# A change to a kernel

A Trainium2 kernel in raw Bass. Each change is traced through the code before it is run; then its result is given, and at the end why.

## The inputs

From the reference program:

~~~python
kernel_name = 'mk_flamingo_gated_d4_seqx_r4_766c80'
~~~

The reference program's inputs, by name, type and shape:

~~~text
x: float32 [4, 512, 512]
ctx_1024: float32 [4, 512, 256]
fside_BxSx2_0: float32 [4, 512, 2]
g_xattn: float32 [4]
g_ffn: float32 [4]
L0_xattn_Wq: float32 [512, 512]
L0_xattn_bq: float32 [512]
L0_xattn_Wk: float32 [256, 512]
L0_xattn_bk: float32 [512]
L0_xattn_Wv: float32 [256, 512]
L0_xattn_bv: float32 [512]
L0_xattn_Wkv_dca: float32 [256, 1024]
L0_xattn_bkv_dca: float32 [1024]
L0_xattn_qn_w: float32 [32]
L0_xattn_qn_b: float32 [32]
L0_xattn_kn_w: float32 [32]
L0_xattn_kn_b: float32 [32]
L0_xattn_kn_dca_w: float32 [32]
L0_xattn_kn_dca_b: float32 [32]
L0_xattn_Wo: float32 [512, 512]
L0_xattn_bo: float32 [512]
L0_ffn_up_weight: float32 [2048, 512]
L0_ffn_down_weight: float32 [512, 2048]
L0_ffn_up_scale: float32 [2048]
L0_ffn_down_scale: float32 [512]
L0_ffn_output_scale: float32 [1]
L1_xattn_Wq: float32 [128, 256]
L1_xattn_bq: float32 [128]
L1_xattn_Wk: float32 [128, 256]
L1_xattn_bk: float32 [128]
L1_ffn_weight: int8 [512, 512]
L1_ffn_w_scale: float32 [512, 1]
L1_ffn_bias: float32 [512]
L2_xattn_in_proj_w: float32 [512, 256]
L2_xattn_conv_w: float32 [512, 4]
L2_xattn_conv_b: float32 [512]
L2_xattn_x_proj_w: float32 [48, 512]
L2_xattn_dt_proj_w: float32 [512, 16]
L2_xattn_dt_proj_b: float32 [512]
L2_xattn_A_log: float32 [512, 16]
L2_xattn_D: float32 [512]
L2_ffn_gate_w: float32 [8, 512]
L2_ffn_w_gate: float32 [8, 512, 352]
L2_ffn_w_up: float32 [8, 512, 352]
L2_ffn_w_down: float32 [8, 352, 512]
L3_xattn_Wq: float32 [512, 512]
L3_xattn_Wkv: float32 [256, 1024]
L3_xattn_Wout: float32 [512, 512]
L3_xattn_bout: float32 [512]
L3_ffn_Wsh_up: float32 [2, 512, 256]
L3_ffn_Wsh_down: float32 [2, 256, 512]
L3_ffn_Wrt_up: float32 [16, 512, 256]
L3_ffn_Wrt_down: float32 [16, 256, 512]
L3_ffn_W_router: float32 [512, 16]
~~~

## The kernel

This version passes the check below. Parts that the changes do not touch are left out, as marked.

~~~python
from contextlib import ExitStack
import numpy as np
import concourse.bass as bass
from concourse import mybir
F32 = mybir.dt.float32
F16 = mybir.dt.float16
I8 = mybir.dt.int8
I32 = mybir.dt.int32
U32 = mybir.dt.uint32
ACT = mybir.ActivationFunctionType
ALU = mybir.AluOpType
AX = mybir.AxisListType
P = 128
B, S, D, C = 4, 512, 512, 256
T = B * S
NT = T // P
TPB = S // P
# ... lines 18 to 24 left out
    def __init__(self, engine, sem, base=0):
        self.engine, self.sem, self.base, self.n = engine, sem, base, 0
# ... lines 27 to 30 left out
class Env:
# ... lines 32 to 34 left out
    def sem(self, name):
        self.names += 1
        handle = self.live.enter_context(self.nc.semaphore(f"{name}_{self.names}"))
        self.sems.append(handle)
        return handle
# ... lines 40 to 59 left out
def tiles_of(nc, ctx, tag):
    def sb(name, shape, dt=F32):
        return ctx.enter_context(nc.sbuf_tensor(f"{tag}_{name}", shape, dt))
    def ps(name, shape, dt=F32):
        return ctx.enter_context(nc.psum_tensor(f"{tag}_{name}", shape, dt))
# ... lines 65 to 69 left out
def setup_block(nc, env):
# ... lines 71 to 79 left out
    with ExitStack() as ctx:
# ... lines 81 to 104 left out
        def _(act):
# ... lines 106 to 108 left out
            nc.scalar.activation(env.ctx_hi[:], ctx32[:], ACT.Copy, scale=SC).then_inc(hi_done, 1)
# ... lines 110 to 121 left out
        last = nc.vector.bn_aggr(out=agg[:, t, :], in_=env.stats[:, t, :])
# ... lines 123 to 125 left out
def norm_block(nc, env, y_hi, y_lo, rows=None, fresh=False):
    NY = 4
    with ExitStack() as ctx:
        env.count += 1
        sb, ps = tiles_of(nc, ctx, f"ln{env.count}")
# ... lines 131 to 139 left out
        def _(sp):
            if rows is not None:
                for t in range(NT):
                    sp.wait_ge(y_ready, t + 1)
                    sp.dma_start(rows[t * P:(t + 1) * P, :], y[:, t % NY, :]).then_inc(row_out[t % NY], 16)
# ... lines 145 to 195 left out
def router_block(nc, env, y_hi, y_lo, w_router, n_exp, coef, routing, th, down_scale, renorm, shared):
    gates, slot, step_expert, step_token = routing
    NS = step_expert.shape[1]
    with ExitStack() as ctx:
        env.count += 1
        sb, ps = tiles_of(nc, ctx, f"rt{env.count}")
        sem = env.sem
# ... lines 203 to 209 left out
        both, tri, ones = sb("both", [P, NT, n_exp], F16), sb("tri", [P, P], F16), sb("ones", [P, P], F16)
        before, where = sb("before", [P, NT, n_exp]), sb("where", [P, NT, n_exp])
# ... lines 212 to 233 left out
        def _(pool):
# ... lines 235 to 238 left out
            nc.gpsimd.memset(ones[:], 1.0).then_inc(tri_done, 1)
# ... lines 240 to 244 left out
        def _(act):
            act.wait_ge(w_in, 16)
            nc.scalar.activation(w_hi[:], w32[:], ACT.Copy, scale=SW).then_inc(hi_done, 1)
# ... lines 248 to 350 left out
def experts_block(nc, env, y_hi, y_lo, w_up, w_down, kind, n_exp, inner, coef):
# ... lines 352 to 359 left out
    with ExitStack() as ctx:
        env.count += 1
        sb, ps = tiles_of(nc, ctx, f"ex{env.count}")
# ... lines 363 to 422 left out
        def _(act):
            def split_hi(e, w, reuse):
# ... lines 425 to 428 left out
                for s, d in zip(src, dst):
                    if binary:
                        nc.scalar.activation(d, s, ACT.Sign).then_inc(w_hi, 1)
                    else:
                        nc.scalar.activation(d, s, ACT.Copy, scale=SW).then_inc(w_hi, 1)
# ... lines 434 to 591 left out
def routed_block(nc, env, rows, slots_out, w_up, w_down, kind, inner, routing, final):
# ... lines 593 to 604 left out
    with ExitStack() as ctx:
        env.count += 1
        sb, ps = tiles_of(nc, ctx, f"mo{env.count}")
# ... lines 608 to 620 left out
        sem = env.sem
# ... lines 622 to 761 left out
        def _(act):
            def y_high(s, w, reuse):
# ... lines 764 to 766 left out
                nc.scalar.activation(y16[0][:, w, :, :], pT[:], ACT.Copy,
                                     scale=SY).then_inc(yh_done, 1)
            def up_high(s, w, j, reuse):
# ... lines 770 to 772 left out
                nc.scalar.activation(up16[0][:, w, j, :, :], up32[:, w, j, :, :], ACT.Copy, scale=SW).then_inc(up_hi, 1)
            def down_high(s, w, reuse):
# ... lines 775 to 777 left out
                for a, b in zip(down_pieces(dn16[0], w), down_pieces(dn32, w)):
                    nc.scalar.activation(a, b, ACT.Copy, scale=SW).then_inc(dn_hi, 1)
            def chunk(s, w, c, first, early):
# ... lines 781 to 791 left out
                nc.scalar.activation(mid16[0][0:n, w, c, :], mid[0:n, q, :], ACT.Copy, scale=smid).then_inc(hi_done, 1)
            def results(s, w):
                act.wait_ge(stored[w], 8 * turns(s, w))
                for h in range(HS):
                    act.wait_ge(dn_done, HS * s + h + 1)
                    nc.scalar.activation(o32[:, w, h, :], po[h][:], ACT.Copy).then_inc(o_done, 1)
# ... lines 798 to 814 left out
            for t in range(NT):
                act.wait_ge(back_in[t % NBK], 32 * (t // NBK + 1))
                nc.scalar.activation(back[:, t % NBK, 0, :], back[:, t % NBK, 0, :], ACT.Copy, scale=gates[:, t, 0:1]
# ... lines 818 to 871 left out
def layer_ffn(nc, env, index):
    ins = env.ins
    with ExitStack() as ctx:
# ... lines 875 to 877 left out
        rows = nc.dram_tensor(f"normalised{index}", (T, D), F32, kind="Internal").ap()
        norm_block(nc, env, y_hi, y_lo, rows, fresh=index == 2)
# ... lines 880 to 883 left out
        def keep(name, shape, dt):
            return ctx.enter_context(nc.sbuf_tensor(f"{name}{env.count}", shape, dt))
# ... lines 886 to 888 left out
        slots_out = nc.dram_tensor(f"slot_results{index}", (NS * SLOTS, D), F32, kind="Internal").ap()
        router = ins["gate_w_t"] if index == 2 else ins["W_router"]
        router_block(nc, env, y_hi, y_lo, router, n_exp, coef, routing, th, 1.0 / (smid * SW), index == 2, shared)
        if index == 2:
            routed_block(nc, env, rows, slots_out, [ins["w_gate"], ins["w_up"]], ins["w_down"], "silu", 352, routing, False)
        else:
            experts_block(nc, env, y_hi, y_lo, [ins["exp_up"]], ins["exp_down"], "gelu", shared, 256, coef)
            routed_block(nc, env, rows, slots_out, [ins["exp_up"]], ins["exp_down"], "gelu", 256, routing, True)
def attention_weights_block(nc, env, w, rope):
    H, HD = (32, 16) if rope else (16, 32)
# ... lines 899 to 904 left out
    with ExitStack() as ctx:
# ... lines 906 to 909 left out
        rows = sb("rows", [w["nb"], D])
# ... lines 911 to 913 left out
        sem = env.sem
# ... lines 915 to 927 left out
        def _(sp):
            for key, name, kk in jobs:
                sp.dma_start(stage[key][:], ins[name].rearrange("(k p) n -> p k n", p=P)).then_inc(w_in[key], 16)
            for i, name in enumerate(w["bias"]):
                sp.dma_start(rows[i:i + 1, :], ins[name].rearrange("(a n) -> a n", a=1)).then_inc(rows_in, 16)
# ... lines 933 to 948 left out
        def _(pool):
# ... lines 950 to 974 left out
            if not rope:
# ... lines 976 to 982 left out
                for i, src in enumerate((env.ctx_hi, env.ctx_lo)):
                    v = src[:].rearrange("p k (b s) -> p k b s", s=S)
                    for k in range(KC):
                        g.tensor_copy(w["cm"][:, i, k, :, 0:TAIL], v[:, k, :, S - P:S - P + TAIL])
                        last = g.tensor_copy(w["cd"][:, i, k, :, TAIL:P], v[:, k, :, S - P + TAIL:S])
# ... lines 988 to 996 left out
        def _(act):
            def high(key):
# ... lines 999 to 1002 left out
                nc.scalar.activation(w[key][0][:], stage[key][:], ACT.Copy, scale=SW).then_inc(hi_done[key], 1)
            high("v")
            act.wait_ge(bias_ready, 1)
            nc.scalar.activation(rhi[:], rows[:], ACT.Copy, scale=SW).then_inc(bias_hi, 1)
# ... lines 1007 to 1019 left out
        def _(dve):
# ... lines 1021 to 1024 left out
            if not rope:
                r3 = rows[0:3, :].rearrange("p (h d) -> p h d", d=HD)
# ... lines 1027 to 1049 left out
            v.scalar_tensor_tensor(out=rlo[:], in0=rows[:], scalar=SW, in1=rhi[:], op0=ALU.mult,
                                   op1=ALU.subtract).then_inc(bias_lo, 1)
            dve.wait_ge(root_done, 1)
            ch.link(v.reciprocal(rstd[:], rstd[:]))
# ... lines 1054 to 1102 left out
        last = nc.tensor.matmul(out, row, bias, start=(n == 0), stop=(n == total - 1))
# ... lines 1104 to 1110 left out
def attention_project_block(nc, env, w, rope):
    H, HD = (32, 16) if rope else (16, 32)
    SK = 2048 // H
    NCH = 2048 // P
    with ExitStack() as ctx:
        env.count += 1
        sb, ps = tiles_of(nc, ctx, f"ap{env.count}")
# ... lines 1118 to 1124 left out
        pt = ps("t", [P, KD, P])
        pk, pq, pv = ps("k", [P, 2, D]), ps("q", [P, 2, D]), ps("v", [P, D])
        pst = ps("st", [P, 2, D])[:].bitcast(F16).rearrange("p b (c q) -> p (b c) q", q=P)
        stk, stq = w["stk"], w["stq"]
        slot, before, used = [], [], {}
        for t in range(NT):
            s = 2 if not rope and t % TPB == TPB - 1 else t % 2
            slot.append(s)
            before.append(used.get(s))
            used[s] = t
        sem = env.sem
# ... lines 1136 to 1269 left out
        def _(act):
            def square(done, out, mm, src, t, scale):
                act.wait_ge(mm, t + 1)
                if t:
                    act.wait_ge(ssk_done if src is pk else ssq_done, t)
                nc.scalar.activation(out[:, 0, :], src[:, t % 2, :], ACT.Square, scale=scale).then_inc(done, 1)
            def roots(done, ss, sums, t, eps, scale):
                act.wait_ge(sums, t + 1)
                nc.scalar.activation(ss[:], ss[:], ACT.Sqrt, bias=eps[:, :], scale=1.0 / (HD * scale * scale)
                                     ).then_inc(done, 1)
            def high_k(t):
                act.wait_ge(k_fin, t + 1)
                if before[t] is not None:
# ... lines 1283 to 1285 left out
                nc.scalar.activation(dst, src, ACT.Copy).then_inc(k_hi, 1)
            def high_q(t):
# ... lines 1288 to 1292 left out
                nc.scalar.activation(dst, src, ACT.Copy).then_inc(q_hi, 1)
            def copy_k(t):
# ... lines 1295 to 1297 left out
                nc.scalar.activation(kto[:, t % 2], pst, ACT.Copy).then_inc(k_ev, 1)
            def y_high(t):
# ... lines 1300 to 1302 left out
                nc.scalar.activation(y_h[:, t % 2], pt[:], ACT.Copy, scale=SY).then_inc(yh_done, 1)
            y_high(0)
            for t in range(NT):
# ... lines 1306 to 1308 left out
                else:
# ... lines 1310 to 1312 left out
                    nc.scalar.activation(vf[:, t % 2, :], pv[:], ACT.Copy, scale=1.0 / (SC * SW)).then_inc(v_read, 1)
# ... lines 1314 to 1355 left out
        def _(dve):
# ... lines 1357 to 1378 left out
            def sums(squares, done, ss, f2, t):
                dve.wait_ge(squares, t + 1)
                v.tensor_reduce(ss[:], heads(f2[:, 0, :]), AX.X, ALU.add).then_inc(done, 1)
            def scaled(rt, ss, src, f, t, read, lows):
                dve.wait_ge(rt, t + 1)
                ch.link(v.reciprocal(ss[:], ss[:]))
# ... lines 1385 to 1408 left out
            for t in range(NT):
# ... lines 1410 to 1414 left out
                else:
                    sums(sqk, ssk_done, ssk, k2, t)
                    values(t)
                    scaled(rtk, ssk, pk, kf, t, k_read, k_lo)
                    sums(sqq, ssq_done, ssq, q2, t)
# ... lines 1420 to 1429 left out
def attention_core_block(nc, env, w, rope):
    H, HD = (32, 16) if rope else (16, 32)
    VC, GH, NP = 32, 4, 2
    NG = H // GH
    MAIN = S if rope else S - 16
    SQK, SM = 64.0, 256.0
    SCALE = float(HD) ** -0.5
    NOUT = 1 if rope else 2
    NR = GH * NOUT
    PTB = 4 if rope else 6
    UPG, NMG = TPB * NP, GH * TPB
# ... lines 1441 to 1447 stand in the diff
        sb, ps = tiles_of(nc, ctx, f"ac{env.count}")
        KT, QT = w["KT"] + [sb("KT1", [P, TPB, 16, P], F16)], w["QT"] + [sb("QT1", [P, 16, S], F16)]
        if rope:
            Vc = w["Vc"]
            V = [sb(f"V{i}", [P, TPB, H, VC]) for i in range(2)]
        else:
            V = [w["Vc"][:].rearrange("p j (h d) -> p j h d", d=HD),
                 sb("Vc1", [P, TPB, D])[:].rearrange("p j (h d) -> p j h d", d=HD)]
            Vd = [w["Vdc"][:].rearrange("p (h d) -> p h d", d=HD), sb("Vdc1", [P, D])[:].rearrange("p (h d) -> p h d", d=HD)]
            ones, which = sb("ones", [P, VC]), sb("which", [P, VC])
            psum3 = sb("psum3", [P, NP, 2, S])
            tmp = sb("tmp", [P, TPB, GH, HD])
        PT = sb("PT", [P, PTB, 2, S])
        oT = sb("oT", [P, 1 if rope else 3, S])
        A = sb("A", [P, TPB, D])
        nmax, mx = sb("nmax", [P, 2, TPB, GH, NOUT]), sb("mx", [P, 2, TPB, NR], F16)
        mrow = sb("mrow", [NR, 2, S], F16)
# ... lines 1465 to 1471 stand in the diff
        v_in = [env.dma_sem("v_in0"), env.dma_sem("v_in1")]
        v_ready, row_in, a_out = sem("v_ready"), [sem("row_in0"), sem("row_in1")], sem("a_out")
# ... lines 1474 to 1479 stand in the diff
        p_added = sem("p_added")
        const_done = sem("core_consts")
        block = ctx.enter_context(nc.Block())
        def of_maximum(m):
            g, r = divmod(m, NMG)
            pair, r = divmod(r, 2 * TPB)
            j, i = divmod(r, 2)
            return g, j, 2 * pair + i
        def of_unit(n):
            g, u = divmod(n, UPG)
            return g, u // NP, u % NP
        def maxima_of(n):
            return range(AHEAD + 2 * n, min(TM, AHEAD + 2 * n + 2))
        def loads(b):
            return (b + 1) // 2 if b % 2 else b // 2
        at_rows = {g * UPG - LEAD: g for g in range(1, TG)}
        ring, use = {}, []
        for m in range(AHEAD):
            use.append(("max", m))
# ... lines 1499 to 1517 stand in the diff
        @block.sync
        def _(sp):
            whole = a_done if rope else a_sum
            for g in range(TG):
                b = g // NG
                sp.wait_ge(rows_ev, g + 1)
                for i in range(2):
# ... lines 1525 to 1528 left out
                if g % NG == 1 and b:
                    sp.wait_ge(whole, b * NG)
                    sp.dma_start(w["a_d"][b - 1], A[:]).then_inc(a_out, 16)
            sp.wait_ge(whole, B * NG)
# ... lines 1533 to 1535 left out
        def _(pool):
# ... lines 1537 to 1544 left out
            def load_values(b):
# ... lines 1546 to 1548 left out
                else:
                    g.dma_start(V[b % 2], src).then_inc(v_in[b % 2], 16)
                    g.dma_start(Vd[b % 2], w["vd_d"][b].rearrange("p (h d) -> p h d", d=HD)).then_inc(v_in[b % 2], 16)
            def spread(b):
                if b:
                    pool.wait_ge(v_in[0], 16 * b)
                if b >= 2:
                    pool.wait_ge(pv_done, (b - 1) * UB)
# ... lines 1557 to 1565 left out
            def partial_sums(G, kt):
                for p in range(NP):
                    n = G * UPG + kt * NP + p
                    pool.wait_ge(exp_done, n + 1)
                    if kt == 1:
                        if G:
                            pool.wait_ge(sum_mm, G)
                        first = PT[:, (n - NP) % PTB]
                    else:
                        pool.wait_ge(p_added, G * 2 * NP + p + 1)
                        first = psum3[:, p]
                    g.tensor_tensor(psum3[:, p], first, PT[:, n % PTB], ALU.add).then_inc(p_added, 1)
            def combine(G):
                pool.wait_ge(b_done, G + 1)
                c0 = G % NG * GH * HD
                av = A[:, :, c0:c0 + GH * HD].rearrange("p j (h d) -> p j h d", d=HD)
# ... lines 1582 to 1599 left out
            else:
                load_values(1)
                g.memset(ones[:], 0.0)
                ch.link(g.memset(which[:], 0.0))
                g.memset(ones[:, 0:1], 1.0)
                ch.link(g.tensor_copy(which[:, 0:2], w["mask"][:]))
                g.sem_inc(const_done, 1)
                output_weights()
                for G in range(TG):
                    b = G // NG
                    if G % NG == 0 and b and b + 1 < B:
                        pool.wait_ge(sT_done, b * UB)
                        pool.wait_ge(pv_done, b * UB)
                        load(b + 1)
                        load_values(b + 1)
                    partial_sums(G, 1)
                    partial_sums(G, 2)
                    if G:
                        combine(G - 1)
                combine(TG - 1)
# ... lines 1620 to 1631 stand in the diff
                if m % (NG * NMG) == 0 and b:
                    pe.wait_ge(kq_in[b % 2], 16 * (1 + TPB) * loads(b))
                slot, previous = ring["max", m]
                reader_of(previous)
                c, base, n = chunk(g, i)
                nc.tensor.matmul(psM[:, slot, :], QT[b % 2][base:base + n, c, j * P:(j + 1) * P], KT[b % 2][base:base + n, :, c, :],
                                 start=True, stop=True).then_inc(s_done, 1)
            def more(n):
                for m in maxima_of(n):
                    scores(m)
            def maxima_rows(g):
                pe.wait_ge(m_ready, g + 1)
                slot, previous = ring["rows", g]
                reader_of(previous)
                out = psM[:, slot, :].bitcast(F16)
# ... lines 1647 to 1649 left out
            def scores_t(n):
                if n >= TU:
                    return
                g, kt, p = of_unit(n)
                b = g // NG
                if n % UPG == 0:
                    pe.wait_ge(row_in[g % 2], 32 * (g // 2 + 1))
                if n >= 2:
                    pe.wait_ge(exp_done, n - 1)
                for i in range(2):
                    c, base, k = chunk(g, 2 * p + i)
                    last = nc.tensor.matmul(psS[:, 2 * (n % 2) + i, :], KT[b % 2][base:base + k, kt, c, :],
                                            QT[b % 2][base:base + k, c, :], start=True, stop=True)
                last.then_inc(sT_done, 1)
            def values(n):
                g, kt, _ = of_unit(n)
                b = g // NG
                if n + 1 - NP == b * UB:
                    if rope:
                        pe.wait_ge(v_ready, b + 1)
                    elif b:
                        pe.wait_ge(v_in[b % 2], 32 * loads(b))
                if kt == 0 and g:
                    pe.wait_ge(o_ev, g)
                pe.wait_ge(exp_done, n + 1)
                for m in range(n + 1 - NP, n + 1):
                    for i in range(2):
                        r = 2 * of_unit(m)[2] + i
# ... lines 1678 to 1714 stand in the diff
            for m in range(AHEAD):
                scores(m)
                if m == NMG + 3:
                    maxima_rows(0)
            scores_t(0)
            scores_t(1)
# ... lines 1721 to 1733 stand in the diff
                    maxima_rows(at_rows[n])
                if g and rope and s == 2:
                    turned(g - 1, 0)
                if g and not rope:
                    if s == 0:
                        sums(g - 1)
                    elif s < 3:
                        turned(g - 1, 2 if s == 1 else 0)
            if rope:
                turned(TG - 1, 0)
            else:
                sums(TG - 1)
                for i in (2, 0, 1):
                    turned(TG - 1, i)
        @block.scalar
        def _(act):
# ... lines 1750 to 1762 stand in the diff
                    act.wait_ge(row_in[g % 2], 32 * (g // 2))
                bank = psM[:, ring["rows", g][0], :]
                nc.scalar.activation(mrow[:, g % 2, :], bank.bitcast(F16)[0:NR, 0:S], ACT.Copy).then_inc(rows_ev, 1)
            def slot_free(n):
                g, kt, p = of_unit(n)
                act.wait_ge(pv_done, n - p + NP)
                if rope:
                    return
                if kt == TPB - 1:
                    act.wait_ge(sum_mm, g + 1)
                else:
                    act.wait_ge(p_added, g * 2 * NP + (kt == 2) * NP + p + 1)
            group_rows(0)
            for n in range(TU):
                g, u = divmod(n, UPG)
                act.wait_ge(sT_done, n + 1)
                if n >= PTB:
                    slot_free(n - PTB)
                nc.scalar.activation(PT[:, n % PTB, :, :], psS[:, 2 * (n % 2):2 * (n % 2) + 2, :], ACT.Exp,
# ... lines 1782 to 1794 stand in the diff
            v = nc.vector
            def maximum(m):
                g, j, i = of_maximum(m)
                dve.wait_ge(s_done, m + 1)
                sc = psM[:, ring["max", m][0], :]
                out = nmax[:, g % 2, j, i:i + 1, :]
                last = v.tensor_reduce(out[:, :, 0], sc[:, 0:MAIN], AX.X, ALU.max)
                if not rope:
                    last = v.tensor_reduce(out[:, :, 1], sc[:, MAIN:S], AX.X, ALU.max)
                last.then_inc(max_done, 1)
                if m == TM - 1:
                    rows(TG - 1)
                elif m % NMG == 0 and m:
                    rows(m // NMG - 1)
            def rows(g):
                dve.wait_ge(max_done, (g + 1) * NMG)
                if g >= 2:
                    dve.wait_ge(rows_T, g - 1)
                src = nmax[:, g % 2, :, :, 0].rearrange("p j (c two) -> p j c two", two=2) if rope else nmax[:, g % 2]
                v.tensor_scalar(mx[:, g % 2].rearrange("p j (two c) -> p j c two", two=2), src, -1.0 / SM, None,
                                ALU.mult).then_inc(m_ready, 1)
            def inverse(g):
# ... lines 1817 to 1825 stand in the diff
                    dve.wait_ge(ot_T, g + 1)
                    if g:
                        dve.wait_ge(a_done, g)
                    ch.link(v.reciprocal(rec[:, :, :, 0], t4[:, :, :, HD]))
                else:
                    dve.wait_ge(inv_done, g + 1)
                    dve.wait_ge(ot_T, 3 * g + 2 + i)
                    if i and g:
                        dve.wait_ge(a_sum, g)
                c0 = g % NG * GH * HD
                av = A[:, :, c0:c0 + GH * HD].rearrange("p j (h d) -> p j h d", d=HD)
# ... lines 1837 to 1858 stand in the diff
def attention_output_block(nc, env, w):
    SA = 64.0
    NA = 3
    with ExitStack() as ctx:
        env.count += 1
        sb, ps = tiles_of(nc, ctx, f"ao{env.count}")
        A = sb("A", [P, B, TPB, D])
        a16 = sb("a16", [P, NA, 2, KD, P], F16)
        pt, pw = [ps(f"t{i}", [P, KD, P]) for i in range(NA)], [ps(f"w{i}", [P, D]) for i in range(NA)]
        sem = env.sem
# ... lines 1869 to 1897 left out
        def _(act):
            for t in range(NT):
# ... lines 1900 to 1902 left out
                nc.scalar.activation(a16[:, t % NA, 0], pt[t % NA][:], ACT.Copy, scale=SA).then_inc(ah_done, 1)
# ... lines 1904 to 1921 left out
def layer_attention(nc, env, index):
    ins = env.ins
    rope = index == 3
    H, HD = (32, 16) if rope else (16, 32)
    with ExitStack() as ctx:
        env.count += 1
        def tile(name, shape, dt=F32):
            return ctx.enter_context(nc.sbuf_tensor(f"{name}_{env.count}", shape, dt))
        def scratch(name, shape, dt):
            return nc.dram_tensor(f"{name}{index}", shape, dt, kind="Internal").ap()
# ... lines 1932 to 1949 left out
        with ExitStack() as core:
            def core_tile(name, shape, dt=F32):
                return core.enter_context(nc.sbuf_tensor(f"{name}_{env.count}", shape, dt))
            w["KT"], w["QT"] = [core_tile("KT0", [P, TPB, 16, P], F16)], [core_tile("QT0", [P, 16, S], F16)]
# ... lines 1954 to 1981 left out
def layer_ffn0(nc, env):
# ... lines 1983 to 1995 left out
    with ExitStack() as ctx:
        env.count += 1
        sb, ps = tiles_of(nc, ctx, f"f0{env.count}")
# ... lines 1999 to 2009 left out
        pu = [ps(f"u{i}", [P, 512]) for i in range(NC)]
        po = [ps(f"o{i}", [P, D]) for i in range(TPB)]
        py, pz = ps("yt", [P, KD, P]), ps("zt", [P, KD, P])
        sem = env.sem
# ... lines 2014 to 2060 left out
        def _(pe):
# ... lines 2062 to 2092 left out
            def turned_in(t):
# ... lines 2094 to 2096 left out
                elif t >= 2:
# ... lines 2098 to 2101 left out
            def turned_out(t):
# ... lines 2103 to 2105 left out
                elif t:
# ... lines 2107 to 2125 left out
        def _(act):
# ... lines 2127 to 2130 left out
            def high_in(t):
# ... lines 2132 to 2135 left out
                nc.scalar.activation(y_hi[:, tb % 2, :, j * P:(j + 1) * P], in_bank(t)[:], ACT.Copy, scale=SY).then_inc(yh_done, 1)
            def high_out(t):
                act.wait_ge(zT_done, t + 1)
                nc.scalar.activation(y1_hi[:, :, t * P:(t + 1) * P], out_bank(t)[:], ACT.Copy, scale=SY).then_inc(zh_done, 1)
# ... lines 2140 to 2151 left out
            def hidden_high(s, c):
# ... lines 2153 to 2160 left out
                nc.scalar.activation(mid_h[:, s % 2, c, :], mid[:, c, :], ACT.Copy, scale=SM).then_inc(hi_done, 1)
            def tap_high(j):
                act.wait_ge(tap_ready, j + 1)
                nc.scalar.activation(tap_h[:, j, :, :], tap[:], ACT.Copy).then_inc(tap_hi, 1)
# ... lines 2165 to 2192 left out
        def _(dve):
# ... lines 2194 to 2196 left out
            ch.link(nc.vector.reciprocal(rstd[:], rstd[:]))
# ... lines 2198 to 2241 left out
            def inverse_roots(i):
                dve.wait_ge(root1_done, i + 1)
                ch.link(nc.vector.reciprocal(rstd1[:, group(i)], rstd1[:, group(i)]))
# ... lines 2245 to 2282 left out
def layer_xattn1(nc, env):
    ins = env.ins
    SQ, SAT = 64.0, 4096.0
    with ExitStack() as ctx:
        env.count += 1
        sb, ps = tiles_of(nc, ctx, f"x1{env.count}")
# ... lines 2289 to 2292 left out
        qk, qk_h, qk_l = sb("qk", [P, 2, S]), sb("qkh", [P, 2, 2, S], F16), sb("qkl", [P, 2, 2, S], F16)
        nm, tot, prob = sb("nm", [P, NPR]), sb("tot", [P, NPR]), sb("prob", [P, NPR, S])
        at_h, at_l = sb("ath", [P, 2, TPB, S], F16), sb("atl", [P, 2, TPB, S], F16)
        pq, pe_, pt, po = ps("q", [P, 2, S]), ps("e", [P, 2, S]), ps("t", [P, 2, 4, P]), ps("o", [P, 2, S])
        sem = env.sem
# ... lines 2298 to 2310 left out
        def _(pe):
            pe.wait_ge(w_done, 1)
            def projected(b):
                if b:
                    pe.wait_ge(q_ev, b)
                for i in range(2):
                    n = 0
                    for wt, c in ((w_h, env.ctx_hi), (w_h, env.ctx_lo), (w_l, env.ctx_hi)):
                        for k in range(KC):
                            last = nc.tensor.matmul(pq[:, i, :], wt[:, i, k, :], c[:, k, b * S:(b + 1) * S],
# ... lines 2321 to 2333 left out
            def turned(t):
# ... lines 2335 to 2353 left out
            for s in range(NT + LAG):
# ... lines 2355 to 2360 left out
                if 0 <= s - 1 < NT:
                    turned(s - 1)
        @block.scalar
        def _(act):
            act.wait_ge(w_in, 64)
            nc.scalar.activation(w_h[:], w32[:], ACT.Copy, scale=SW).then_inc(w_hi, 1)
            def projected(b):
# ... lines 2368 to 2377 left out
                nc.scalar.activation(qk_h[:, b % 2, :, :], qk[:], ACT.Copy, scale=SQ).then_inc(qh_done, 1)
# ... lines 2379 to 2384 left out
            def high(t):
# ... lines 2386 to 2389 left out
                nc.scalar.activation(at_h[:, b % 2, :, j * P:(j + 1) * P], pt[:, t % 2, :, :], ACT.Copy,
# ... lines 2391 to 2400 left out
        def _(dve):
# ... lines 2402 to 2410 left out
            def maximum(t):
                v = nm[:, t % NPR:t % NPR + 1]
                dve.wait_ge(e_done, t + 1)
                c.link(nc.vector.tensor_reduce(v, pe_[:, t % 2, :], AX.X, ALU.max))
                nc.vector.tensor_scalar(v, v, -1.0 / (SQ * SQ), None, ALU.mult).then_inc(m_done, 1)
            def normalise(t):
                v = tot[:, t % NPR:t % NPR + 1]
                dve.wait_ge(p_done, t + 1)
                c.link(nc.vector.reciprocal(v, v))
# ... lines 2420 to 2434 left out
            for s in range(NT + LAG + 2):
                if s < NT:
                    maximum(s)
# ... lines 2438 to 2448 left out
def layer_ffn1(nc, env):
# ... lines 2450 to 2459 left out
    u, delta, du = lasting("u", [P, B * KD, S]), lasting("delta", [P, B * KD, S]), lasting("du", [P, B * KD, S])
    bc = lasting("bc", [P, B, S], F16)
    env.ssm_tiles = (u, delta, du, bc)
    with ExitStack() as ctx:
        env.count += 1
        sb, ps = tiles_of(nc, ctx, f"f1{env.count}")
# ... lines 2466 to 2473 left out
        xp, dtw, xd = sb("xp", [P, KD, XD]), sb("dtw", [R, D]), sb("xd", [XD, S])
        t1, t2 = sb("t1", [P, KD, S]), sb("t2", [P, 2, S])
        w8 = t1[:, 0, :].bitcast(I32)
        pt = ps("t", [P, KD, P], F16)
        po = [ps(f"o{i}", [P, D]) for i in range(2)]
        pu = [ps(f"u{i}", [P, S]) for i in range(2)]
        px, pd = ps("x", [P, S]), ps("d", [P, 2, S])
        sem = env.sem
# ... lines 2482 to 2487 left out
        d_mm, d_ev, z_done, s_done, q_done, du_done = (sem(n) for n in (
            "dt_mm", "dt_ev", "exp_abs", "s_ready", "q_sq", "du_done"))
        inv_done, delta_done = sem("inverse"), sem("delta_done")
# ... lines 2491 to 2541 left out
        def _(pe):
            def convolution(m):
# ... lines 2544 to 2547 left out
                for j in range(TAPS - 1, -1, -1):
                    shift = TAPS - 1 - j
                    for ww, cc in ((tap_h, env.ctx_hi), (tap_h, env.ctx_lo), (tap_l, env.ctx_hi)):
                        for k in range(KC):
                            last = nc.tensor.matmul(pu[m % 2][:, shift:S], ww[:, j, k, c * P:(c + 1) * P],
# ... lines 2553 to 2566 left out
            def step_sizes(i):
                b, h = divmod(i, 2)
                pe.wait_ge(x_ev, b + 1)
                if i:
                    pe.wait_ge(d_ev, i)
# ... lines 2572 to 2575 left out
            def turned(t):
# ... lines 2577 to 2609 left out
        def _(act):
            act.wait_ge(cb_in, 16)
            act.wait_ge(w_in, 16)
            nc.scalar.activation(w16[:], w8.bitcast(I8).rearrange("p (k n) -> p k n", k=KD), ACT.Copy).then_inc(w_done, 1)
# ... lines 2614 to 2619 left out
            def evacuate(t):
# ... lines 2621 to 2623 left out
                nc.scalar.activation(qT[:, t % 2, :, :], pt[:], ACT.Copy).then_inc(t_ev, 1)
            def projected(b):
# ... lines 2626 to 2628 left out
                nc.scalar.activation(xd[:], px[0:XD, :], ACT.Copy).then_inc(x_ev, 1)
                nc.scalar.activation(bc[0:XD, b, :], px[0:XD, :], ACT.Copy, scale=SB).then_inc(bch, 1)
            def inverse(i):
                h = i % 2
                act.wait_ge(d_mm, i + 1)
                for c in range(2):
                    nc.scalar.activation(du[:, 2 * i + c, :], pd[:, c, :], ACT.Abs, bias=dtb[:, 2 * h + c:2 * h + c + 1])
                for c in range(2):
                    last = nc.scalar.activation(delta[:, 2 * i + c, :], pd[:, c, :], ACT.Relu,
                                                bias=dtb[:, 2 * h + c:2 * h + c + 1])
                last.then_inc(d_ev, 1)
                act.wait_ge(d_ev, i + 1)
                nc.scalar.activation(half(du, i), half(du, i), ACT.Exp, scale=-1.0).then_inc(z_done, 1)
                act.wait_ge(z_done, i + 1)
                if i >= 2:
                    act.wait_ge(delta_done, i - 1)
                nc.scalar.activation(half(t1, h), half(du, i), ACT.Ln, bias=two[:]).then_inc(inv_done, 1)
                act.wait_ge(inv_done, 2 * i + 1)
                nc.scalar.activation(half(t1, h), half(t1, h), ACT.Exp, scale=-1.0).then_inc(inv_done, 1)
# ... lines 2648 to 2672 left out
        def _(dve):
# ... lines 2674 to 2721 left out
            def ratio(i):
                z, r = half(du, i), half(t1, i % 2)
                dve.wait_ge(inv_done, 2 * i + 2)
# ... lines 2725 to 2766 left out
def ssm_scan_block(nc, env, u, delta, du, bc):
    NS, R = 16, 16
    W = 2
    NP = KD // W
    NG = B * NP
# ... lines 2772 to 2774 left out
    with ExitStack() as ctx:
        env.count += 1
        sb, ps = tiles_of(nc, ctx, f"sc{env.count}")
# ... lines 2778 to 2784 left out
        py = ps("y", [P, W, S])
        pb, pc, dA = ps("b", [P, S]), ps("c", [P, S]), ps("dA", [P, 2, W, S])
        sem = env.sem
        a_in, a_done, sel_done, own = sem("A_in"), sem("A_exp"), sem("selectors"), sem("scan_dve")
# ... lines 2789 to 2828 left out
        def _(pe):
# ... lines 2830 to 2840 left out
            def turned(gp):
# ... lines 2842 to 2856 left out
            def rows(r):
# ... lines 2858 to 2877 left out
        def _(act):
            act.wait_ge(a_in, 16)
            nc.scalar.activation(A[:], A[:], ACT.Exp).then_inc(a_done, 1)
            act.wait_ge(a_done, 2)
            act.wait_ge(cleared, 1)
            def gates(b):
                if b:
                    act.wait_ge(yg_done, b * NP)
# ... lines 2886 to 2890 left out
            for m in range(NU):
# ... lines 2892 to 2901 left out
                nc.scalar.activation(cs[:, m % 2, :], pc[:], ACT.Copy).then_inc(c_ev, 1)
# ... lines 2903 to 2910 left out
        def _(dve):
            ch = Chain(dve, own)
            nc.vector.memset(dA[:, :, :, 0:1], 0.0).then_inc(cleared, 1)
            dve.wait_ge(a_done, 1)
            nc.vector.tensor_scalar(A[:], A[:], -1.0, None, ALU.mult).then_inc(a_done, 1)
# ... lines 2916 to 2982 left out
    rope = np.arange(16).reshape(2, 4, 2).transpose(2, 0, 1).reshape(-1)
# ... lines 2984 to 3031 left out
~~~

## The check

Each version is built for the chip and then run in the instruction-level simulator with its race detector on. The run must end, and the outputs must be finite and agree with the reference within bounds. A version can fail by a data race, a semaphore race, a deadlock, NaN or inf, wrong values, a read of memory that it has not written, or a refusal by the build. The simulator fills memory that was never written with NaN and refuses most reads of bytes that still belong to an earlier tile.

## Change 1, to the kernel above

~~~diff
--- before.py
+++ after.py
@@ -1441,7 +1441,7 @@
     UB = NG * UPG
     TG, TU, TM = B * NG, B * UB, B * NG * NMG
     LEAD = 8
-    NRING = 3 if rope else 2
+    NRING = 3
     AHEAD = NMG + 2 + 2 * LEAD
     with ExitStack() as ctx:
         env.count += 1
@@ -1465,7 +1465,6 @@
         rec = sb("rec", [P, TPB, GH, NOUT])
         wo = sb("wo", [P, D])
         psS, psM, po = ps("S", [P, 4, S]), ps("M", [P, NRING, S]), ps("o", [P, S])
-        px = None if rope else ps("x", [P, S])
         sem = env.sem
         own, pown = sem("ac_dve"), sem("ac_pool")
         kq_in, wo_in = [env.dma_sem("kq_in0"), env.dma_sem("kq_in1")], env.dma_sem("wo_in")
@@ -1474,6 +1473,7 @@
         s_done, max_done, m_ready, rows_T, rows_ev = (sem("scores"), sem("maxima"), sem("max_rows"), sem("rows_T"),
                                                       sem("rows_ev"))
         sT_done, exp_done, pv_done = sem("scoresT"), sem("exp"), sem("pv")
+        dca_mm = sem("dca")
         o_ev, d_ev, sum_mm, sum_ev = sem("group_ev"), sem("dca_ev"), sem("sums"), sem("sums_ev")
         ot_T, inv_done, a_done, b_done, a_sum = (sem("group_T"), sem("inverse"), sem("attn_norm"), sem("dca_norm"),
                                                  sem("attn_sum"))
@@ -1499,19 +1499,32 @@
             if m == NMG + 3:
                 use.append(("rows", 0))
         for n in range(0, TU, 2):
-            use += [("max", m) for m in maxima_of(n)] + [("max", m) for m in maxima_of(n + 1)]
+            g, s = n // UPG, n % UPG // 2
+            if g and s == 3 and not rope:
+                use.append(("turned", g - 1, 1))
+            use += [("max", m) for m in maxima_of(n)]
+            if s == TPB - 1 and not rope:
+                use.append(("dca", g))
+            use += [("max", m) for m in maxima_of(n + 1)]
             if n in at_rows:
                 use.append(("rows", at_rows[n]))
-            if rope and n % UPG == 4 and n >= UPG:
-                use.append(("turned", n // UPG - 1))
-        if rope:
-            use.append(("turned", TG - 1))
+            if g and s == 0 and not rope:
+                use.append(("sums", g - 1))
+            if g and s == 1 and not rope:
+                use.append(("turned", g - 1, 2))
+            if g and s == 2:
+                use.append(("turned", g - 1, 0))
+        if not rope:
+            use += [("sums", TG - 1), ("turned", TG - 1, 2)]
+        use.append(("turned", TG - 1, 0))
+        if not rope:
+            use.append(("turned", TG - 1, 1))
         for i, x in enumerate(use):
             ring[x] = (i % NRING, use[i - NRING] if i >= NRING else None)
-        def turned_bank(g):
-            return psM[:, ring["turned", g][0], :] if rope else px[:]
-        def heads_of(g):
-            return turned_bank(g).rearrange("p (j h c) -> p j h c", h=GH, c=VC)
+        def bank_of(*x):
+            return psM[:, ring[x][0], :]
+        def heads_of(g, i):
+            return bank_of("turned", g, i).rearrange("p (j h c) -> p j h c", h=GH, c=VC)
         def chunk(g, i):
             h = g % NG * GH + i
             return (h // 2, 64 * (h % 2), 64) if rope else (h, 0, P)
@@ -1620,12 +1633,21 @@
         @block.tensor
         def _(pe):
             def reader_of(x):
-                if x is not None and x[0] == "max":
-                    pe.wait_ge(max_done, x[1] + 1)
-                elif x is not None and x[0] == "rows":
-                    pe.wait_ge(rows_ev, x[1] + 1)
-                elif x is not None:
-                    pe.wait_ge(a_done, x[1] + 1)
+                if x is None:
+                    return
+                kind, g = x[:2]
+                if kind == "max":
+                    pe.wait_ge(max_done, g + 1)
+                elif kind == "rows":
+                    pe.wait_ge(rows_ev, g + 1)
+                elif kind == "dca":
+                    pe.wait_ge(d_ev, g + 1)
+                elif kind == "sums":
+                    pe.wait_ge(sum_ev, g + 1)
+                elif x[2] == 2:
+                    pe.wait_ge(inv_done, g + 1)
+                else:
+                    pe.wait_ge(b_done if x[2] else a_done, g + 1)
             def scores(m):
                 g, j, i = of_maximum(m)
                 b = g // NG
@@ -1678,37 +1700,38 @@
                         last = nc.tensor.matmul(po[r * VC:(r + 1) * VC, :], V[b % 2][:, kt, g % NG * GH + r, :],
                                                 PT[:, m % PTB, i, :], start=(kt == 0), stop=(kt == TPB - 1))
                 if not rope and kt == TPB - 1:
-                    if g:
-                        pe.wait_ge(b_done, g)
+                    reader_of(ring["dca", g][1])
+                    last.then_inc(pv_done, NP)
                     for m in range(n + 1 - NP, n + 1):
                         for i in range(2):
                             r = 2 * of_unit(m)[2] + i
-                            last = nc.tensor.matmul(px[r * VC:(r + 1) * VC, :], Vd[b % 2][:, g % NG * GH + r, :],
+                            last = nc.tensor.matmul(bank_of("dca", g)[r * VC:(r + 1) * VC, :],
+                                                    Vd[b % 2][:, g % NG * GH + r, :],
                                                     PT[:, m % PTB, i, :], start=True, stop=True)
-                last.then_inc(pv_done, NP)
+                    last.then_inc(dca_mm, 1)
+                else:
+                    last.then_inc(pv_done, NP)
             def sums(g):
                 if g == 0:
                     pe.wait_ge(const_done, 1)
-                pe.wait_ge(d_ev, g + 1)
+                reader_of(ring["sums", g][1])
                 pe.wait_ge(p_added, (g + 1) * 2 * NP)
                 for r in range(GH):
-                    nc.tensor.matmul(px[r * VC:(r + 1) * VC, :], ones[:], psum3[:, r // 2, r % 2, :], start=True, stop=False)
+                    nc.tensor.matmul(bank_of("sums", g)[r * VC:(r + 1) * VC, :], ones[:], psum3[:, r // 2, r % 2, :], start=True, stop=False)
                 for r in range(GH):
                     n = g * UPG + (TPB - 1) * NP + r // 2
-                    last = nc.tensor.matmul(px[r * VC:(r + 1) * VC, :], which[:], PT[:, n % PTB, r % 2, :], start=False,
-                                            stop=True)
+                    last = nc.tensor.matmul(bank_of("sums", g)[r * VC:(r + 1) * VC, :], which[:], PT[:, n % PTB, r % 2, :],
+                                            start=False, stop=True)
                 last.then_inc(sum_mm, 1)
             def turned(g, i):
-                if rope:
-                    reader_of(ring["turned", g][1])
-                    pe.wait_ge(o_ev, g + 1)
-                elif i == 2:
+                reader_of(ring["turned", g, i][1])
+                if i == 2:
                     pe.wait_ge(sum_ev, g + 1)
                 elif i == 0:
-                    pe.wait_ge(inv_done, g + 1)
+                    pe.wait_ge(o_ev, g + 1)
                 else:
-                    pe.wait_ge(a_done, g + 1)
-                bank = turned_bank(g)
+                    pe.wait_ge(d_ev, g + 1)
+                bank = bank_of("turned", g, i)
                 for j in range(TPB):
                     last = nc.tensor.transpose(bank[:, j * P:(j + 1) * P], oT[:, i, j * P:(j + 1) * P], env.id32[:])
                 last.then_inc(ot_T, 1)
@@ -1721,13 +1744,10 @@
             for n in range(0, TU, 2):
                 g, s = n // UPG, n % UPG // 2
                 scores_t(n + 2)
-                if not rope:
-                    scores_t(n + 3)
                 if g and s == 3 and not rope:
                     turned(g - 1, 1)
                 more(n)
-                if rope:
-                    scores_t(n + 3)
+                scores_t(n + 3)
                 values(n + 1)
                 more(n + 1)
                 if n in at_rows:
@@ -1750,13 +1770,8 @@
             def group_out(g):
                 act.wait_ge(pv_done, (g + 1) * UPG)
                 if g:
-                    act.wait_ge(ot_T, g if rope else 3 * g)
+                    act.wait_ge(ot_T, g if rope else 3 * g - 1)
                 nc.scalar.activation(oT[:, 0, :], po[:], ACT.Copy).then_inc(o_ev, 1)
-                if not rope:
-                    nc.scalar.activation(oT[:, 1, :], px[:], ACT.Copy).then_inc(d_ev, 1)
-            def sums_out(g):
-                act.wait_ge(sum_mm, g + 1)
-                nc.scalar.activation(oT[:, 2, :], px[:], ACT.Copy).then_inc(sum_ev, 1)
             def group_rows(g):
                 act.wait_ge(rows_T, g + 1)
                 if g >= 2:
@@ -1782,13 +1797,9 @@
                                      scale=SCALE / (SQK * SQK)).then_inc(exp_done, 1)
                 if u == 1 and g:
                     group_out(g - 1)
-                if u == 3 and g and not rope:
-                    sums_out(g - 1)
                 if n - 3 in at_rows:
                     group_rows(at_rows[n - 3])
             group_out(TG - 1)
-            if not rope:
-                sums_out(TG - 1)
         @block.vector
         def _(dve):
             ch = Chain(dve, own)
@@ -1817,9 +1828,9 @@
                 dve.wait_ge(ot_T, 3 * g + 1)
                 if g:
                     dve.wait_ge(b_done, g)
-                v.reciprocal(rec[:], heads_of(g)[:, :, :, 0:NOUT]).then_inc(inv_done, 1)
+                v.reciprocal(rec[:], heads_of(g, 2)[:, :, :, 0:NOUT]).then_inc(inv_done, 1)
             def normed(g, i):
-                b, t4 = g // NG, heads_of(g)
+                b, t4 = g // NG, heads_of(g, i)
                 if g % NG == 0 and b and i == 0:
                     dve.wait_ge(a_out, 16 * b)
                 if rope:
@@ -1837,22 +1848,38 @@
                 spread = rec[:, :, :, i:i + 1].to_broadcast([P, TPB, GH, HD])
                 v.tensor_tensor(tmp[:] if i else av, t4[:, :, :, 0:HD], spread, ALU.mult
                                 ).then_inc(b_done if i else a_done, 1)
+            def dca_out(g):
+                dve.wait_ge(dca_mm, g + 1)
+                if g:
+                    dve.wait_ge(ot_T, 3 * g)
+                v.tensor_copy(oT[:, 1, :], bank_of("dca", g)).then_inc(d_ev, 1)
+            def sums_out(g):
+                dve.wait_ge(sum_mm, g + 1)
+                if g:
+                    dve.wait_ge(ot_T, 3 * g - 2)
+                v.tensor_copy(oT[:, 2, :], bank_of("sums", g)).then_inc(sum_ev, 1)
             for m in range(AHEAD):
                 maximum(m)
             for n in range(0, TU, 2):
                 g, s = n // UPG, n % UPG // 2
                 if g and s == 3 and not rope:
                     normed(g - 1, 1)
-                for k in (n, n + 1):
-                    for m in maxima_of(k):
-                        maximum(m)
+                for m in maxima_of(n):
+                    maximum(m)
+                if s == TPB - 1 and not rope:
+                    dca_out(g)
+                for m in maxima_of(n + 1):
+                    maximum(m)
+                if g and s == 0 and not rope:
+                    sums_out(g - 1)
+                if g and s == 1 and not rope:
+                    inverse(g - 1)
                 if g and s == 2:
                     normed(g - 1, 0)
-                if g and s == 1 and not rope:
-                    inverse(g - 1)
             if rope:
                 normed(TG - 1, 0)
             else:
+                sums_out(TG - 1)
                 inverse(TG - 1)
                 for i in range(2):
                     normed(TG - 1, i)
~~~

### Trace

1. The hunks, in order.
- `NRING` becomes 3 without rope too, so `psM` grows by one bank.
- `px` is removed.
- New semaphore `dca_mm`.
- `use` gains "dca", "sums" and "turned" (g, i) entries, and `bank_of` replaces `turned_bank`.
- `reader_of` maps each kind to its reader's semaphore.
- `values`: the dca matmuls go to a ring bank, `pv_done` moves to the last V matmul, and `dca_mm` goes on the last dca matmul.
- `sums` and `turned` use ring banks and `reader_of`.
- The PE loop issues `scores_t(n + 3)` after `more(n)` in both modes.
- `group_out` waits `3 * g - 1`, and the ACT copies of `px` are removed.
- ACT calls of `sums_out` are removed.
- DVE: `heads_of(g, i)`, new `dca_out` and `sums_out`, new loop order.

2. Constants without rope. H=16, NG=4, UPG=8, NMG=16, UB=32, TG=16, TU=128, TM=256, AHEAD=34, PTB=6. PSUM holds `psS` 4 banks, `psM` 3 and `po` 1, which is 8, the same total as the old 4+2+1+1. With rope only the key changes, to ("turned", g-1, 0) at s == 2, and `reader_of` still reaches `a_done`.

3. Does `use` match the order of PE? Per trip PE runs turned(g-1,1) at s=3, more(n), values(n+1) (dca when kt=3, that is s=3), more(n+1), rows, then sums at s=0, turned 2 at s=1, turned 0 at s=2. The tail is sums, 2, 0, 1. The list has the same order. `at_rows` holds n=8g-8, always s=0, so rows come before sums in both.

4. Does every ring user have one reader whose semaphore is waited on?
- max: DVE, `max_done`; rows: ACT, `rows_ev`.
- dca: `d_ev`, incremented by `dca_out`; sums: `sum_ev`.
- turned 2: `inverse`, `inv_done`; turned 0: `normed`, `a_done`; turned 1: `b_done`.

Each increments once per g, so g+1 is the right value. Each write waits for the reader of the user three places back, and every matmul group opens with `start=True` in a bank it holds alone.

5. Can the ring deadlock? DVE order per trip is normed 1, maxima(n), dca_out, maxima(n+1), sums_out, inverse, normed 0, which is the `use` order without rows, so DVE meets readers in production order. The rows reader is ACT. `group_rows(g)` runs after exp of n+3, and the third user after rows is written in PE trip n+2: at n=0 it is max 38 (38 is next, then 39, 40), at later groups sums, then two maxima. Correcting the n=0 count: the users after rows(1) are 38, 39, 40, so max 40 reuses the bank, in more(3) of trip 2. At n=8 the users are sums(0), then the two maxima of more(10), the second reusing the bank. That wait needs exp(11), which needs sT_done ≥ 12. `scores_t(11)` is issued in trip 8 as n+3, before. Between exp(9) and exp(11) ACT runs `group_out(0)`, needing pv_done ≥ 8, given in trip 6. exp(10) and exp(11) need `slot_free(4)` and `slot_free(5)`: kt=2, `p_added` ≥ 3 and 4, which Pool gives after exp 4 and 5. No cycle forms here.

6. `slot_free` for kt=3: exp(12) needs `slot_free(6)`, sum_mm ≥ 1, given at the end of trip 8. `scores_t(14)` in trip 12 waits exp_done ≥ 13, later than that. sums(0) needs p_added ≥ 4, already traced. For G=1, Pool's `partial_sums(1, 1)` waits sum_mm ≥ 1 and exp(10), and `combine(0)` waits b_done ≥ 1 from trip 14, after both partial sums. These are all reachable.

7. `pv_done` now fires before the dca matmuls finish. Who relied on it for them?
- `slot_free` for kt=3 also waits `sum_mm` ≥ g+1, on a later matmul. The Trainium skill, page "TensorE: Matmul & The Clock Gate", states that matmuls start and end in program order, so the PT slots are released properly.
- `group_out` reads only `po`, written by the V matmuls.
- Pool reloads `Vd`; see step 8.

`last.then_inc(pv_done, NP)` follows a `reader_of` wait in the text but attaches to the earlier matmul, once, and `last` is rebound before `dca_mm`.

8. The reload of `Vd`. At G = 4b, for b=1 and b=2, Pool runs `pool.wait_ge(sT_done, b * UB)`, `pool.wait_ge(pv_done, b * UB)`, `load(b + 1)`, `load_values(b + 1)`. For b=1 this writes `Vd[2 % 2]` = `Vd[0]` by `g.dma_start(Vd[b % 2], ...)`. The last readers of `Vd[0]` are the dca matmuls of g=3 in values(31), PE trip 30. pv_done reaches 32 on the last V matmul of values(31), which precedes them. Before the change the increment sat on the last dca matmul and covered them.

9. Does another Pool wait cover dca(3)? sT_done ≥ 32 comes from `scores_t(31)`, trip 28. The previous Pool trip, G=3, waits exp_done up to 30, sum_mm ≥ 3 (sums(2), trip 24) and `combine(2)` with b_done ≥ 3. That is normed(2,1) at the head of DVE trip 30, which follows turned(2,1) at the head of PE trip 30, before values(31). `dca_out(3)` comes after it on DVE. Neither `dca_mm`, `d_ev` nor sum_mm ≥ 4 is waited before the DMA; sum_mm ≥ 4 is first waited in `partial_sums(4, 1)`, after `load_values`. The body of `load` is left out; the printed lines order nothing. PE can also stall between the increment and the dca matmuls, on `reader_of(ring["dca", 3][1])`, which is turned(2,1)'s `b_done`. The DMA write of batch 2 into `Vd[0]` and PE's read of batch 0 are unordered: a data race, repeated for b=2 on `Vd[1]` with dca(7).

10. The planes of `oT`. ot_T counts 3g+1 for turned 2, 3g+2 for turned 0, 3g+3 for turned 1.
- `group_out(g)` overwrites plane 0 and needs turned(g-1,0) = 3g-1, as written.
- `dca_out(g)` overwrites plane 1 and needs 3g, as written.
- `sums_out(g)` overwrites plane 2 and needs 3g-2, as written.
- Reads wait `sum_ev`, `o_ev`, `d_ev` ≥ g+1 for planes 2, 0, 1.

All 128 partitions of the dca and sums banks are written, 4 × 32, before the whole-bank copy. A DVE fp32 copy from PSUM to SBUF is legal.

11. `rec` and `po`. `inverse(g)` waits b_done ≥ g; normed(g-1,0) ran earlier on DVE, and a_done ≥ g is passed on through PE's ring waits. The order inverse, normed 0, normed 1 is unchanged. `po` reuse still waits `o_ev` at kt=0. `psS` reuse keeps its `exp_done` wait wherever `scores_t` is called.

12. Weighing. The build fits 8 banks, the ring is consistent and no cycle was found. The one fault is the move of `pv_done` ahead of the dca matmuls, which leaves the `Vd` reload at G=4 unordered with the reads of dca(3). The missing order holds on every schedule, so the race detector is expected to report it in the non-rope attention layer, ahead of any effect on values. The forecast is a data race.

Verdict before the run: it fails with a data race (chance of passing: 13 in 100).

### Result

The version failed with a data race.

~~~text
RaceCondition: Single-core race (core 0)
WRITE(Vdc_1) without proper synchronization with prior op READ(Vdc_1) which is PE instruction #1385, but this WRITE is only synchronized with PE instructions through #1384. The current op is SDMA packets on SWDGE queue 0 (qPoolDynamic) engines 0,1,2,3,4,5,6,7,8,9,10,11,12,13,14,15 (#17 on engine 0).
Prior Instruction I-3486 :  PE Matmult wait:S[dca_norm_97]>=3 out=[dt.float32@ac4_M_set+1024:[[1536, 32], [1, 512]]] in=[dt.float32@ac4_PT_set:[[6144, 128], [1, 512]], dt.float32@Vdc_1_set+384:[[512, 128], [1, 32]]] start_tensor_calc=True stop_tensor_calc=True tile_size=(128, 32) tile_position=(0, 0) 
Current Instruction I-2795 :  PL DMACopy out=[dt.float32@Vdc_1_set:[[512, 128], [1, 512]]] in=[dt.float32@values_dca0_set+131072:[[512, 128], [1, 512]]] queue=qPoolDynamic mode=Copy oob_is_err=True cce_op=AluOpType.bypass single_packet=False ant_dge_precooked=False  update:S[v_in0_75]+=16
~~~

## Trying a fix

Steps 8 and 9 found this. PE #1385 is the first dca matmul of g=3 (`Vdc_1_set+384`, waiting `dca_norm_97` ≥ 3); #1384 carries `pv_done`. The DMA loads batch 2. Pool must wait for `dca_mm` ≥ `b * NG` before `load_values(b + 1)`.

~~~diff
--- before.py
+++ after.py
@@ -1625,4 +1625,5 @@
                         pool.wait_ge(pv_done, b * UB)
                         load(b + 1)
+                        pool.wait_ge(dca_mm, b * NG)
                         load_values(b + 1)
                     partial_sums(G, 1)
~~~

`dca_mm` rises once per group, so 4 and 8 cover dca(3) and dca(7), the last readers before each `Vd` reload. The new risk is a deadlock. dca(3) needs exp 31 and `b_done` ≥ 3; the Pool work behind them, `partial_sums(3, 1)` and `combine(1)`, comes before this wait. The early `pv_done` remains. The `PT` slots stay covered by `sum_mm`. A fault in later groups or the tail could still be hidden, though the traced ring there is consistent. Chance of passing: 88 in 100.

The patched version passed the check.

The run confirms that Pool's wait for `dca_mm` ≥ `b * NG` orders both `Vd` reloads, and that neither a deadlock nor a later fault was hidden; the patched version was not run on a chip. The patch cures the fault and keeps the early `pv_done`. The try's link from `b_done` ≥ 3 back to `combine(1)` goes through `a_sum`, whose increment stands in lines that are left out; the passing run bears out only that no deadlock formed. The patch asks for more order than the race needs, since the reload of `V` now waits for the dca matmuls too. A wait inside `load_values`, just before the `Vd` DMA, would spare that.

## Why change 1 failed

The deciding rule, from the message and the code, is that a DMA that overwrites a buffer last read by a compute instruction of another engine than the one that issues it must be ordered after that read, through a wait, direct or by a chain, on an increment that comes once that read has ended. In the passing kernel `pv_done` rose on the last dca matmul, so Pool's existing wait covered those reads. On a chip the accesses are equally unordered and batch 2 values could reach batch 0's result; how often the DMA would win is not run.

The trace in hindsight. Steps 8 and 9 decided it: they followed the moved increment to the reload and named the unordered reads. Step 5's "at n=0 it is max 38" is false; the third user after rows(1) is max 40, as the step itself then recounts. Its "trip n+2" also fails for the last rows, at n=112: the maxima have run out, and the third user is turned(13,0) in trip 116. Step 4's "in a bank it holds alone" is true of a ring user, not of a matmul group: the four groups of `sums`, like the four dca matmuls, share one bank, each on its own 32 partitions. None of these slips bears on the race. Step 9 rested on the left-out body of `load`; the result settles that it adds no order covering these reads. The PE stall named in step 9 does not widen the window, since Pool passes the same `b_done` ≥ 3 in `combine(2)` before the DMA. The repeat at b=2 was not reported, since the failing run stopped at b=1; the wait in the patched version, 8 there, covers it.

To carry over. When a semaphore increment moves to an earlier instruction on an engine, list every waiter of that semaphore and check which buffers the instructions now left behind it still read or write, and what each waiter then does to those buffers, reloads by DMA included.
